# A change to a kernel

A Trainium2 kernel in raw Bass. Each change is traced through the code before it is run; then its result is given, and at the end why.

## The inputs

The reference program's inputs, by name, type and shape:

~~~text
x: float32 [3125, 256]
src: int32 [53125]
dst: int32 [53125]
edge_type_200: int32 [53125]
edge_weight: float32 [53125]
L0_gnn_Ws: float32 [4, 256, 64]
L0_gnn_bs: float32 [4, 64]
L0_gnn_aw: float32 [4, 129]
L0_gnn_ab: float32 [4]
L0_ffn_gate_w: float32 [256, 16]
L0_ffn_gate_b: float32 [16]
L0_ffn_w1: float32 [16, 256, 512]
L0_ffn_w2: float32 [16, 256, 512]
L0_ffn_w3: float32 [16, 512, 256]
L1_gnn_rel_emb: float32 [200, 256]
L1_gnn_weight_neighbor: float32 [256, 256]
L1_gnn_a: float32 [768, 1]
L1_gnn_W3: float32 [768, 768]
L1_gnn_loop_weight: float32 [256, 256]
L1_gnn_evolve_loop_weight: float32 [256, 256]
L1_ffn_attention_mask: float32 [8, 1, 1, 256]
L1_ffn_wr: float32 [256, 1]
L1_ffn_br: float32 [1]
L1_ffn_w1: float32 [256, 1024]
L1_ffn_b1: float32 [1024]
L1_ffn_w2: float32 [1024, 256]
L1_ffn_b2: float32 [256]
~~~

## The kernel

This version passes the check below. Parts that the changes do not touch are left out, as marked.

~~~python
from contextlib import ExitStack
import numpy as np
import concourse.bass as bass
from concourse import mybir
F32 = mybir.dt.float32
I32 = mybir.dt.int32
BF16 = mybir.dt.bfloat16
ALU = mybir.AluOpType
ACT = mybir.ActivationFunctionType
AX = mybir.AxisListType
P = 128
DEPTH = 4
TPG = 4
TPUS = (1, 1)
class Chain:
    def __init__(self, eng, sem):
        self.eng, self.sem, self.n, self.i, self.per = eng, sem, 0, None, 0
# ... lines 18 to 24 left out
        self.i, self.per, self.at, self.start = i, per, self.n, start
# ... lines 26 to 28 left out
def build(nc, a, out):
# ... lines 30 to 39 left out
    KD = D // P
    MT = (2 * N + NE * (P - 1)) // P
# ... lines 42 to 58 left out
    def sb(name, shape, dt=F32, c=ctx):
        return c.enter_context(nc.sbuf_tensor(name, shape, dt))
    def ps(name, shape, c):
        return c.enter_context(nc.psum_tensor(name, shape, F32))
    phase_sems = []
    def sem(name):
        phase_sems.append(nc.alloc_semaphore(name=name))
        return phase_sems[-1]
# ... lines 67 to 70 left out
    X = sb("X", [P, NT, D])
# ... lines 72 to 77 left out
    ident_b = sb("ident_b", [P, P], BF16)
# ... lines 79 to 82 left out
    before = sb("before", [P, P])
# ... lines 84 to 89 left out
    def hold(eng, name):
        eng.sem_inc(turn[name], 1)
    def ring(G, depth):
        def pipeline(eng, ahead, behind, step, besides=()):
            for s in range(-ahead, depth):
                step(s, None)
            at = 1
            for turns, beside in besides:
                with eng.Fori(at, at + turns) as q:
                    for r in range(depth):
                        step(None, (q, r))
                        beside(q, r)
                at += turns
            if at < G // depth - 1:
                with eng.Fori(at, G // depth - 1) as q:
                    for r in range(depth):
                        step(None, (q, r))
            for s in range((G // depth - 1) * depth, G + behind):
                step(s, None)
        def locate(s, dyn, shift):
            if dyn is None:
                g = s + shift
                return None if g < 0 or g >= G else (g, g // depth, g % depth)
            q, r = dyn
            return q * depth + (r + shift), q + (r + shift) // depth, (r + shift) % depth
        def back(eng, s, g, n, per=1, extra=0):
            if not isinstance(g, int) or g - n >= 0:
                eng.wait_ge(s, (g - n + 1) * per + extra)
# ... lines 118 to 137 left out
    class Dense:
# ... lines 139 to 171 left out
        def scalar_std(self, act, i, t0, n):
# ... lines 173 to 175 left out
            nc.scalar.activation(var, var, ACT.Sqrt, bias=eps[:, :], scale=1.0 / D).then_inc(self.std, 1)
# ... lines 177 to 186 left out
        def scaled(self, act, at):
# ... lines 188 to 191 left out
            nc.scalar.activation(self.xn[:, r, :], X[:, bass.ds(t, 1), :].rearrange("p a d -> p (a d)"), ACT.Identity,
                                 bias=norm_of[:, 1, bass.ds(t, 1)], scale=norm_of[:, 3, bass.ds(t, 1)])\
# ... lines 194 to 217 left out
        def run_pe(self, pe, weight):
            def step(s, dyn):
                nxt, now = (self.locate(s, dyn, d) for d in (1, 0))
                if nxt is not None:
                    self.transposes(pe, nxt)
                if now is not None:
                    self.products(pe, now, weight)
# ... lines 225 to 228 left out
        def run_dve(self, dve, use):
            def step(s, dyn):
                soon, now = (self.locate(s, dyn, d) for d in (2, 0))
                if soon is not None:
                    self.norm(dve, soon)
                if now is not None:
                    dve.wait_ge(self.product, now[0] + 1)
                    use(now)
# ... lines 237 to 293 left out
    CB = 25
# ... lines 295 to 302 left out
    TILES = 4 * P
    CHUNKS = TILES * P // CK
    assert E == EP * EC and EC % CB == 0 and N < PIECE and ROWS <= P and NBLK * NB <= 512
    UNITS = [(E + NT * (u * P - 1)) // (u * P) for u in TPUS]
    GROUPS = [-(-n * u // TPG) for n, u in zip(UNITS, TPUS)]
# ... lines 308 to 310 left out
    KINDS = (1, 2)
# ... lines 312 to 317 left out
    unumber = sb("unumber", [P, 4])
# ... lines 319 to 325 left out
    seg_d = [dram(f"edge_rows{l}", (TILES, KINDS[l] * P), BF16) for l in range(2)]
# ... lines 327 to 335 left out
    class EdgeSort:
# ... lines 337 to 458 left out
        def chunks(self, link, work):
# ... lines 460 to 464 left out
            delta, step = by_block(flat[7]), by_block(flat[5])
# ... lines 466 to 555 left out
        def row_hots(self, act, k, rows):
# ... lines 557 to 559 left out
            for c in range(ACT_HOTS):
                ins = nc.scalar.activation(at[:, c, :], iota[0:EP, 0:ROWS], ACT.Abs, scale=-1.0,
                                           bias=self.posf[:, k * CB + c:k * CB + c + 1])
            ins.then_inc(self.spaced, 1)
            act.wait_ge(self.spaced, k - FIRST_HOT + 1)
            nc.scalar.activation(at, at, ACT.Relu, scale=-1.0, bias=ones[0:EP, 0:1]).then_inc(self.row_hot, 1)
# ... lines 566 to 689 left out
    with ExitStack() as c:
# ... lines 691 to 732 left out
        with nc.Block() as block:
            @block.sync
            def _(sp):
# ... lines 736 to 744 left out
                sp.dma_start(awb[:, :, :].rearrange("p h o -> p (h o)"),
                             a["L0_gnn_aw"].rearrange("h o -> (h o)").partition_broadcast(P)).then_inc(wloaded, 16)
                sp.dma_start(biasrow[:, 0:D],
                             a["L0_gnn_bs"].rearrange("h o -> (h o)").partition_broadcast(P)).then_inc(wloaded, 16)
# ... lines 749 to 757 left out
                def store(s, dyn):
                    t, q, r = dn.locate(s, dyn, 0)
                    sp.wait_ge(fready, t + 1)
                    sp.dma_start(table0[bass.ds(t * P, P), :], frow[:, r, :]).then_inc(fstored[r], 16)
# ... lines 762 to 766 left out
            def _(pool):
# ... lines 768 to 791 left out
                g.tensor_copy(ident_b[:, :], ident[:, :]).then_inc(consts, 1)
# ... lines 793 to 802 left out
            def _(dve):
# ... lines 804 to 851 left out
                def features(at):
# ... lines 853 to 857 left out
                    v.tensor_tensor(own_f[0][:, 0, bass.ds(t, 1), :].rearrange("p a h -> p (a h)"),
# ... lines 859 to 895 left out
    end_phase()
    def edge_phase(l, c, table, width, accw, acc, heads, post):
        tag = f"e{l}_"
        tpu = TPUS[l]
        units = TPG // tpu
        rows = sb(tag + "rows", [P, DEPTH, TPG, width + (R // 2 if l else 0)], c=c)
# ... lines 902 to 912 stand in the diff
        names = ("oh_ready", "ohT_ready", "ohR_ready", "off_ready", "own_e", "own_used", "score", "weight", "payload",
                 "summed", "added", "gidx_ready", "counted", "table_done", "acc_zero", "weight_kept")
        S = {n: sem(tag + n) for n in names}
        terms = heads * 3
        seen = sb(tag + "own_of_unit", [P, terms, UNITS_L[l]], BF16, c=c)
        ownT = sb(tag + "own_turned", [NT, terms, P], BF16, c=c)
        at_tile = sb(tag + "at_tile", [NT, UNITS_L[l]], BF16, c=c)
# ... lines 920 to 926 stand in the diff
            @block.sync
            def _(sp):
                if post.get("sync"):
# ... lines 930 to 947 stand in the diff
                def step(s, dyn):
                    at = locate(s, dyn, 0)
                    if at is None:
                        return
                    g, q, r = at
                    back(pool, S["summed"], g, DEPTH)
                    pool.wait_ge(S["gidx_ready"], g + 1)
                    hold(pool, "pool")
                    for t in range(TPG):
                        pool.indirect_dma_start(
                            out=rows[:, r, t, 0:width], out_offset=None, in_=table,
                            in_offset=bass.IndirectOffsetOnAxis(ap=gidx[:, r, t:t + 1], axis=0))\
                            .then_inc(fetched[r], 16)
                pipeline(pool, 0, 0, step)
            @block.vector
            def _(dve):
# ... lines 964 to 966 left out
                v.tensor_scalar(at_tile[:, :], unit_tile[l][0:NT, 0:UNITS_L[l]], unumber[0:NT, 0:1], None, ALU.is_equal)\
# ... lines 968 to 973 left out
                for k in range(terms):
                    dve.wait_ge(own_spread, k + 1)
                    v.tensor_copy(seen[:, k, :], psO[:, 3 if k % 2 else k // 2 % 3, 0:UNITS_L[l]])\
                        .then_inc(own_kept, 1)
                dve.wait_ge(S["acc_zero"], 2)
                if post.get("bulk"):
# ... lines 980 to 995 stand in the diff
                        hold(dve, "dve")
                def tiles_of(at):
                    g, q, r = at
                    hold(dve, "dve")
                    return nc.values_load_multi_w_load_instructions(
                        unit_tile[l][0:1, bass.ds(g * units, units)], engines=[mybir.EngineType.DVE], min_val=0,
                        max_val=NT - 1, skip_runtime_bounds_check_because="starts counted up to a unit, less one")[1]
                def add(at, tiles, j):
# ... lines 1004 to 1008 left out
                    d = acc[:, bass.ds(tiles[j], 1), :].rearrange("p a w -> p (a w)")
                    v.tensor_tensor(d, d, psO[:, units * (r % (4 // units)) + j, 0:accw], ALU.add).then_inc(S["added"], 1)
                def step(s, dyn):
                    nxt, now, last = (locate(s, dyn, d) for d in (2, 0, -2))
                    if last is not None:
                        tiles = tiles_of(last)
                    for j, score in enumerate(post["score"]):
                        if now is not None:
                            score(dve, v, now, rows, psA, sc, S, fetched)
                        if last is not None and j < units:
                            add(last, tiles, j)
                    if now is not None:
                        for payload in post["payload"]:
                            payload(dve, v, now, rows, psA, sc, oh, S)
                    if nxt is not None:
                        onehots(nxt)
                    if s == GROUPS[l] and post.get("dve_after"):
                        post["dve_after"](dve)
                pipeline(dve, 2, 2, step, post.get("dve_besides", ()))
            @block.scalar
            def _(act):
                def indices(at):
                    g, q, r = at
                    if not isinstance(g, int) or g >= DEPTH:
                        act.wait_ge(fetched[r], q * (16 * TPG))
                        hold(act, "act")
                    nc.scalar.activation(gidx[:, r, :], other[l][:, bass.ds(g * TPG, TPG)], ACT.Copy)\
# ... lines 1036 to 1044 stand in the diff
                    nc.scalar.activation(ohT[:, r % 2, :, :], off_row[:, :, :], ACT.Relu, scale=-1.0, bias=ones[:, 0:1])\
                        .then_inc(S["ohT_ready"], 1)
                def step(s, dyn):
                    soon, nxt, now = (locate(s, dyn, d) for d in (3, 2, 0))
                    if now is not None:
                        post["exp"](act, now, rows, psA, sc, S)
                    if soon is not None:
                        indices(soon)
                    if nxt is not None:
                        if l:
                            turned_hots(nxt)
                        post["counts"](act, nxt, rows, oh, S)
                pipeline(act, 3, 0, step, post.get("act_besides", ()))
            @block.tensor
            def _(pe):
                per = min(4, terms)
                for k in range(terms):
                    ins = pe.matmul(psO[0:NT, k // per, k % per * P:(k % per + 1) * P],
                                    own[l][:, :, :, :].rearrange("p t h j -> p t (h j)")[:, :, k], ident_b[:, :],
                                    start=True, stop=True)
                    if k % per == per - 1:
                        ins.then_inc(own_turned, 1)
                pe.wait_ge(tile_marked, 1)
                pe.wait_ge(own_placed, terms // per)
                for k in range(terms):
                    if k >= 2:
                        pe.wait_ge(own_kept, k - 1)
# ... lines 1072 to 1090 stand in the diff
                                pe.matmul(out, ohR[:, r % 2, 0, t, :], relcol[:, 0, :], start=False, stop=False)
                                ins = pe.matmul(out, ohR[0:R - P, r % 2, 1, t, :], relcol[0:R - P, 1, :], start=False,
                                                stop=True)
                        ins.then_inc(S["own_e"], 1)
                    if last is not None:
                        g, q, r = last
                        pe.wait_ge(S["payload"], g + 1)
                        if post.get("spread"):
                            pe.wait_ge(S["weight_kept"], g + 1)
                        pe.wait_ge(S["counted" if l else "oh_ready"], g + 1)
                        for t in range(TPG):
                            u = t // tpu
                            if t % tpu == 0:
                                back(pe, S["added"], g, 4 // units, per=units, extra=u + 1 - units)
# ... lines 1105 to 1111 stand in the diff
        with ExitStack() as c:
            edge_term = sb("edge_term", [P, ST[0], H], c=c)
            awe = sb("awe", [P, H, 2 * O + 1], c=c)
            abb = sb("abb", [P, H], c=c)
            s_score, own_summed = sem("l0_score_steps"), sem("l0_own_summed")
            def l0_sync(sp, S):
                sp.dma_start(awe[:, :, :].rearrange("p h o -> p (h o)"),
                             a["L0_gnn_aw"].rearrange("h o -> (h o)").partition_broadcast(P)).then_inc(S["table_done"], 16)
                sp.dma_start(abb[:, :], a["L0_gnn_ab"].partition_broadcast(P)).then_inc(S["table_done"], 16)
# ... lines 1121 to 1131 left out
            def l0_own(dve, v, at, rows, psA, sc, S, fetched):
                g, q, r = at
                dve.wait_ge(S["own_e"], g + 1)
                v.tensor_reduce(sc[:, r % 2, :, :], psA[:, r % 2, 0:TPG * H * 3]
                                .rearrange("p (t h j) -> p t h j", t=TPG, h=H), AX.X, ALU.add).then_inc(S["own_used"], 1)
            def l0_edge(dve, v, at, rows, psA, sc, S, fetched):
                g, q, r = at
                s = sc[:, r % 2, :, :]
                dve.wait_ge(S["own_used"], g + 1)
                v.tensor_tensor(s, s, edge_term[:, bass.ds(g * TPG, TPG), :], ALU.add).then_inc(own_summed, 1)
            def l0_pair(dve, v, at, rows, psA, sc, S, fetched):
# ... lines 1143 to 1145 left out
                dve.wait_ge(fetched[r], q * (16 * TPG) + 16 * TPG)
                v.tensor_tensor(s, s, rows[:, r, :, D:D + H], ALU.add).then_inc(s_score, 1)
            def l0_clamp(dve, v, at, rows, psA, sc, S, fetched):
# ... lines 1149 to 1152 left out
            def spread(psA, r):
                return psA[:, r % 2, 3 * TPG * H:4 * TPG * H].rearrange("p (t h) -> p t h", t=TPG)
            def l0_exp(act, at, rows, psA, sc, S):
# ... lines 1156 to 1159 left out
                nc.scalar.activation(spread(psA, r), sc[:, r % 2, :, :], ACT.Exp).then_inc(S["weight"], 1)
            apart = sb("apart", [P, TPG, P], c=c)
            spaced = sem("l0_spaced")
            def l0_hot(act, at, rows, oh, S):
                g, q, r = at
                act.wait_ge(S["oh_ready"], g)
                hold(act, "act")
                for t in range(TPG):
                    ins = nc.scalar.activation(apart[:, t, :], iota[:, 0:P], ACT.Abs, scale=-1.0,
                                               bias=seg[0][:, bass.ds(g * TPG + t, 1)])
                ins.then_inc(spaced, 1)
                if not isinstance(g, int) or g >= DEPTH:
                    act.wait_ge(S["summed"], g - (DEPTH - 1))
                act.wait_ge(spaced, g + 1)
                nc.scalar.activation(oh[:, r, :, :], apart[:, :, :], ACT.Relu, scale=-1.0, bias=ones[:, 0:1])\
                    .then_inc(S["oh_ready"], 1)
            def l0_payload(dve, v, at, rows, psA, sc, oh, S):
# ... lines 1177 to 1179 left out
                v.tensor_tensor(f, f, spread(psA, r).unsqueeze(3).to_broadcast([P, TPG, H, O]), ALU.mult)\
# ... lines 1181 to 1183 left out
            HOT_TURNS, RUN_TURNS = NB // 2, NBLK // 2 + 1
            W3_TURNS = 3 * KD // 2
            assert NB % 2 == 0 and DEPTH == 4 and HOT_TURNS + RUN_TURNS + W3_TURNS <= GROUPS[0] // DEPTH - 2
            bucket_marked, block_run = sem("l1_bucket_marked"), sem("l1_block_run")
            nought = ps("nought", [P, 512], c)
            nothing = nought[0:EP, 0:1].to_broadcast([EP, NB * CB])
# ... lines 1190 to 1202 stand in the diff
                if r % 2 == 0:
                    j = (q - (HOT_TURNS + RUN_TURNS)) * 2 + r // 2
                    nc.vector.wait_ge(w3_loaded, 64)
                    hold(nc.vector, "dve")
                    row = w3r[:, bass.ds(j, 1), :].rearrange("p a n -> p (a n)")
                    nc.vector.scalar_tensor_tensor(row, row, 1.0, arow[:, :], ALU.mult, ALU.mult,
                                                   accum_out=wcol[:, bass.ds(j, 1)])
            def l1_hot(q, r):
                if r % 2 == 0:
                    b = (q - 1) * 2 + r // 2
                    hold(nc.vector, "dve")
                    nc.vector.tensor_scalar(es1.hot[:, :, bass.ds(b, 1), :].rearrange("p k a c -> p k (a c)"),
                                            keyb1[:, :].rearrange("p (k c) -> p k c", c=CB),
                                            iota[0:EP, bass.ds(b, 1)], None, ALU.is_equal).then_inc(bucket_marked, 1)
            def l1_runs(q, r):
                n = NB * CB
                if r % 2 == 0:
                    k = (q - (1 + HOT_TURNS)) * 2 + r // 2
                    nc.vector.wait_ge(bucket_marked, NB)
                    hold(nc.vector, "dve")
                    at = bass.ds(k * n, n)
                    nc.vector.tensor_tensor_scan(flat_run[0:EP, at], flat_hot[0:EP, at], nothing,
                                                 0.0, ALU.add, ALU.max).then_inc(block_run, 1)
            def l1_totals(dve):
                n = NB * CB
                at = slice((NBLK - 1) * n, NBLK * n)
                nc.vector.tensor_tensor_scan(flat_run[0:EP, at], flat_hot[0:EP, at], flat_hot[0:EP, at],
                                             0.0, ALU.add, ALU.max).then_inc(block_run, 1)
                dve.wait_ge(block_run, NBLK)
                es1.totals_of_runs()
            edge_phase(0, c, table0, A0, A0, acc0, H,
# ... lines 1234 to 1240 stand in the diff
            dn.leaving = [sem(f"ln1_stored{r}") for r in range(CH)]
            gw = sb("gw", [P, KD, NE], c=c)
            gb = sb("gb", [P, NE], c=c)
            prob = sb("prob", [P, NT, NE], c=c)
            pick = sb("pick", [P, NT, NE], c=c)
            col = sb("col", [P, 8, NT], c=c)
# ... lines 1247 to 1250 left out
            srt.unumber = sb("unumber2", [P, MT], c=c)
            zero = sb("zero", [P, 8, D], c=c)
            psE = ps("sort1_ps", [P, 3, 512], c)
# ... lines 1254 to 1275 left out
            with nc.Block() as block:
                @block.sync
                def _(sp):
                    sp.dma_start(gw[:, :, :], a["L0_ffn_gate_w"].rearrange("(j p) e -> p j e", p=P)).then_inc(gloaded, 16)
                    sp.dma_start(gb[:, :], a["L0_ffn_gate_b"].partition_broadcast(P)).then_inc(gloaded, 16)
# ... lines 1281 to 1287 left out
                    def store(s, dyn):
                        t, q, r = dn.locate(s, dyn, 0)
                        sp.wait_ge(dn.normed, t + 1)
                        sp.dma_start(token_d[bass.ds((t + 1) * P, P), :], dn.xn[:, r, :]).then_inc(dn.leaving[r], 16)
                    dn.pipeline(sp, 0, 0, store)
# ... lines 1293 to 1296 left out
                def _(pool):
                    nc.gpsimd.memset(zero[:, 0, :], 0.0).then_inc(zset, 1)
                    nc.gpsimd.iota(srt.unumber[:, :], [[1, MT]], base=0, channel_multiplier=0,
# ... lines 1300 to 1303 left out
                def _(dve):
# ... lines 1305 to 1311 left out
                    def prepare(i, j):
                        t0 = i * CH
                        at = slice(t0, t0 + CH)
# ... lines 1315 to 1400 left out
                    column, row = psE[:, 0, 0:MT], psE[:, 0, MT:2 * MT]
# ... lines 1402 to 1409 left out
                def _(act):
# ... lines 1411 to 1430 left out
                    for t in range(NT):
                        ins = nc.scalar.activation(second[:, t, :], iota_b[:, 0:P], ACT.Abs, scale=-1.0,
                                                   bias=lowf[:, t:t + 1])
                    ins.then_inc(low_spaced, 1)
                    act.wait_ge(low_spaced, 1)
                    nc.scalar.activation(second, second, ACT.Relu, scale=-1.0, bias=ones[:, 0:1]).then_inc(low_marked, 1)
# ... lines 1437 to 1460 left out
            with ExitStack() as cc:
# ... lines 1462 to 1491 left out
                xland = [sem(f"m_xland{r}") for r in range(DEPTH)]
                wland = [sem(f"m_wland{r}") for r in range(WD)]
                ystored = [sem(f"m_ystored{r}") for r in range(DEPTH)]
# ... lines 1495 to 1509 left out
                pipeline, locate, back = ring(MT, WD)
                with nc.Block() as block:
                    @block.sync
                    def _(sp):
                        def step(s, dyn):
                            t, q, r = locate(s, dyn, 0)
                            back(sp, S["h2"], t, WD)
                            hold(sp, "sp")
                            e = sp.value_load(texp[0:1, bass.ds(t, 1)], min_val=0, max_val=NE - 1)
                            for w, d in ((w1s, a["L0_ffn_w1"]), (w2s, a["L0_ffn_w2"]), (w3s, a["L0_ffn_w3"])):
                                if w is w3s:
                                    back(sp, S["y"], t, WD)
                                sp.dma_start(w[r], d[bass.ds(e, 1), :, :]
                                             .rearrange("e (j p) n -> p (e j) n", p=P)).then_inc(wland[r], 16)
# ... lines 1524 to 1527 left out
                    def _(pool):
                        for s in range(1 - DEPTH, MT + 2):
                            t = s + DEPTH - 1
                            if t < MT:
                                if t >= DEPTH:
                                    pool.wait_ge(S["turned"], t - DEPTH + 1)
                                pool.indirect_dma_start(
                                    out=xs[:, t % DEPTH, :], out_offset=None, in_=token_d,
                                    in_offset=bass.IndirectOffsetOnAxis(ap=slot_row[:, 0, t:t + 1], axis=0))\
                                    .then_inc(xland[t % DEPTH], 16)
                            if s == 0:
                                nc.gpsimd.memset(ordered1, 0.0).then_inc(cleared, 1)
                            if s >= 2:
                                t = s - 2
                                pool.wait_ge(S["y_copied"], t + 1)
                                pool.indirect_dma_start(
                                    out=chosen_d,
                                    out_offset=bass.IndirectOffsetOnAxis(ap=slot_row[:, 1, t:t + 1], axis=0),
                                    in_=ys[:, t % DEPTH, :], in_offset=None).then_inc(ystored[t % DEPTH], 16)
# ... lines 1547 to 1549 left out
                        for r in range(DEPTH):
                            pool.wait_ge(ystored[r], 16 * (MT // DEPTH))
# ... lines 1552 to 1589 left out
                    def _(act):
                        for s in range(-1, MT + 1):
# ... lines 1592 to 1604 left out
                            if s >= 1:
                                t = s - 1
                                act.wait_ge(S["y"], t + 1)
                                if t >= DEPTH:
                                    act.wait_ge(ystored[t % DEPTH], t // DEPTH * 16)
# ... lines 1610 to 1612 left out
                    def _(pe):
                        for s in range(-1, MT + 1):
                            if s + 1 < MT:
                                t = s + 1
                                pe.wait_ge(xland[t % DEPTH], t // DEPTH * 16 + 16)
# ... lines 1618 to 1652 left out
    with ExitStack() as c4:
# ... lines 1654 to 1656 left out
        with ExitStack() as c:
            wl = sb("wl", [P, KD, 2 * D], c=c)
            with ExitStack() as cc:
# ... lines 1660 to 1676 left out
                with nc.Block() as block:
                    @block.sync
                    def _(sp):
# ... lines 1680 to 1690 left out
                        def store(s, dyn):
                            t, q, r = dn.locate(s, dyn, 0)
                            sp.wait_ge(fready, t + 1)
                            sp.dma_start(table1[bass.ds(t * P, P), :], frow[:, r, :]).then_inc(fstored[r], 16)
# ... lines 1695 to 1704 left out
                    def _(dve):
# ... lines 1706 to 1725 left out
                        def mix(t, j):
                            xt, row = (m[:, t, :] for m in (X, token_rows[j]))
                            v.scalar_tensor_tensor(xt, row, wts[:, j, t:t + 1], xt, ALU.mult, ALU.add).then_inc(mixed, 1)
# ... lines 1729 to 1741 left out
                        for s in range(-LEAD, NT + 2):
                            t = s + LEAD
                            prior, last = (dn.locate(s, None, d) for d in (-2, -1))
# ... lines 1745 to 1754 left out
                            if last is not None:
                                rests(last)
# ... lines 1757 to 1771 left out
                    def _(act):
                        def step(s, dyn):
                            now, last, prior = (dn.locate(s, dyn, d) for d in (0, -1, -2))
                            if (s + 3) % CH == 0 and s + 3 < NT:
                                i = (s + 3) // CH
                                dn.scalar_std(act, i, i * CH, CH)
                            if s + 2 >= 0 and s + 2 < NT:
                                act.wait_ge(moved, (s + 2) // CH + 1)
                                dn.scaled(act, dn.locate(s, None, 2))
                            if now is not None:
                                t, q, r = now
                                if not isinstance(t, int) or t >= CH:
                                    act.wait_ge(turned_kept, t - (CH - 1))
                                    hold(act, "act")
                                dn.copy(act, now)
                            if prior is not None:
                                t, q, r = prior
                                act.wait_ge(dn.used, t + 1)
                                nc.scalar.activation(parts[:, r, 2:2 + D], rest1[:, r, :], ACT.Copy)\
                                    .then_inc(mid_ready, 1)
                            if last is not None:
                                t, q, r = last
                                act.wait_ge(dn.product, t + 1)
                                if not isinstance(t, int) or t >= CH:
                                    act.wait_ge(fstored[r], q * 16)
                                hold(act, "act")
                                nc.scalar.activation(frow[:, r, 0:1], dn.psF[:, r % 2, D:D + 1], ACT.Copy)
                                nc.scalar.activation(own_f[1][:, 0, bass.ds(t, 1), :].rearrange("p a h -> p (a h)"),
                                                     dn.psF[:, r % 2, D + 1:W1], ACT.Copy)
                                nc.scalar.activation(parts[:, r, 2 + 2 * D:T1], dn.psF[:, r % 2, 0:D], ACT.Copy)\
                                    .then_inc(high_ready, 1)
                                nc.scalar.activation(loops[:, bass.ds(t, 1), 0:D].rearrange("p a n -> p (a n)"),
                                                     dn.xT[:, r, :, :].rearrange("p j n -> p (j n)"), ACT.Copy)\
                                    .then_inc(turned_kept, 1)
                        ready_table(act, ACT.Sqrt)
                        for s in range(-3, NT + 2):
                            step(s, None)
                    @block.tensor
                    def _(pe):
# ... lines 1811 to 1822 left out
                        def step(s, dyn):
                            nxt, now = (dn.locate(s, dyn, d) for d in (1, 0))
                            if nxt is not None:
                                dn.transposes(pe, nxt)
                            if now is not None:
                                t, q, r = now
                                dn.products(pe, now, wn)
                        dn.pipeline(pe, 1, 0, step)
                end_phase()
            inverse = sb("inverse", [P, 2, TPG], c=c)
            over = sb("one_over_sum", [P, 2, TPG], c=c)
            pipeline, locate, back = ring(GROUPS[1], DEPTH)
            mine = sb("own_sum1", [P, 2, TPG], c=c)
            tail, own_summed, leaked = (sem("l1_" + n) for n in ("tail", "own_summed", "leaked"))
            away = sb("away", [P, TPG, R], BF16, c=c)
            measured = sem("l1_measured")
            def l1_counts(act, at, rows, oh, S):
# ... lines 1840 to 1842 left out
                hold(act, "act")
                for t in range(TPG):
                    ins = nc.scalar.activation(away[:, t, :], iota_b[:, :], ACT.Abs, scale=-1.0,
                                               bias=etype1[:, bass.ds(g * TPG + t, 1)])
                ins.then_inc(measured, 1)
                back(act, S["summed"], g, DEPTH)
                act.wait_ge(measured, g + 1)
                nc.scalar.activation(counts[:, :, T1:T1 + R], away[:, :, :], ACT.Relu, scale=-1.0, bias=ones[:, 0:1])\
                    .then_inc(S["counted"], 1)
# ... lines 1852 to 1858 stand in the diff
                s = sc[:, r % 2, :, :]
                dve.wait_ge(S["own_used"], g + 1)
                dve.wait_ge(fetched[r], q * (16 * TPG) + 16 * TPG)
                v.tensor_tensor(s, rows[:, r, :, 0:1], mine[:, r % 2, :].unsqueeze(2), ALU.add).then_inc(own_summed, 1)
            def l1_leak(dve, v, at, rows, psA, sc, S, fetched):
                g, q, r = at
                s = sc[:, r % 2, :, :]
                dve.wait_ge(own_summed, g + 1)
                v.scalar_tensor_tensor(s, s, 0.01, s, ALU.mult, ALU.max).then_inc(leaked, 1)
            def l1_shift(dve, v, at, rows, psA, sc, S, fetched):
# ... lines 1869 to 1872 left out
            def l1_exp(act, at, rows, psA, sc, S):
                g, q, r = at
                act.wait_ge(S["score"], g + 1)
                nc.scalar.activation(over[:, r % 2, :], sc[:, r % 2, :, 0], ACT.Exp, scale=-1.0)
                nc.scalar.activation(sc[:, r % 2, :, :], sc[:, r % 2, :, :], ACT.Exp).then_inc(S["weight"], 1)
            def l1_inverse(dve, v, at, rows, psA, sc, oh, S):
# ... lines 1879 to 1883 left out
            def l1_share(dve, v, at, rows, psA, sc, oh, S):
                g, q, r = at
                dve.wait_ge(tail, g + 1)
                hold(dve, "dve")
                for t in range(TPG):
                    ins = v.tensor_scalar(oh[:, r, t, :], iota_b[:, 0:P], seg[1][:, bass.ds(g * TPG + t, 1)],
                                          inverse[:, r % 2, t:t + 1], ALU.is_equal, ALU.mult)
                ins.then_inc(S["payload"], 1)
            psL = ps("psL", [P, 512], c)
            staged = sb("turned_tile", [P, KD, P], c=c)
            staged_ready, looped, loop_kept = sem("l1_staged"), sem("l1_looped"), sem("l1_loop_kept")
            def l1_act_beside(q, r):
                act = nc.scalar
                tile = loops[:, bass.ds(q - 1, 1), :].rearrange("p a n -> p (a n)")
                if r == 0:
                    hold(act, "act")
                    act.activation(staged[:, :, :].rearrange("p j n -> p (j n)"), tile[:, 0:D], ACT.Copy)\
                        .then_inc(staged_ready, 1)
                if r == 2:
                    act.wait_ge(looped, q)
                    hold(act, "act")
                    act.activation(tile, psL[:, :], ACT.Copy).then_inc(loop_kept, 1)
            def l1_pe_beside(q, r):
                pe = nc.tensor
                if r == 1:
# ... lines 1909 to 1912 left out
                    pe.matmul(psL[:, D:2 * D], ident[:, :], X[:, bass.ds(q - 1, 1), :].rearrange("p a d -> p (a d)"),
# ... lines 1914 to 1917 left out
            def l1_product(pe, out, oh, rows, r, t, start, stop):
                lhs, row = oh[:, r, t, :], rows[:, r, t, :].bitcast(BF16)
                pe.matmul(out[:, 0:A1], lhs, row[:, 2 + 2 * D:T1 + R], start=start, stop=False)
                pe.matmul(out[:, 0:D], lhs, row[:, 2:2 + D], start=False, stop=False)
                return pe.matmul(out[:, 0:D], lhs, row[:, 2 + D:2 + 2 * D], start=False, stop=stop)
            edge_phase(1, c, table1, T1 // 2, A1, acc1, 1,
                       dict(counts=l1_counts, score=(l1_own, l1_pair, l1_leak, l1_shift), exp=l1_exp,
                            payload=(l1_inverse, l1_share), product=l1_product,
                            sync=l1_sync, act_besides=((NT, l1_act_beside),), pe_besides=((NT, l1_pe_beside),)))
        with ExitStack() as c:
# ... lines 1928 to 1931 left out
            psC = ps("psC", [P, 2, 512], c)
            psG = ps("psG", [P, 2, 512], c)
# ... lines 1934 to 1936 left out
            pipeline, locate, back = by_tiles
            with nc.Block() as block:
                @block.vector
                def _(dve):
                    v = nc.vector
                    link = Chain(dve, chain).link
                    def update(s, dyn):
                        t, q, r = locate(s, dyn, 0)
                        b = r % 2
                        at = bass.ds(t, 1)
# ... lines 1947 to 1949 left out
                        hold(dve, "dve")
# ... lines 1951 to 1953 left out
                        if not isinstance(t, int) or t >= 1:
                            dve.wait_ge(updated, t)
                            hold(dve, "dve")
# ... lines 1957 to 1960 left out
                    pipeline(dve, 0, 0, update)
# ... lines 1962 to 1964 left out
                def _(act):
                    def step(s, dyn):
                        soon, nxt = (locate(s, dyn, d) for d in (2, 1))
                        if nxt is not None:
                            t, q, r = nxt
                            act.wait_ge(cturned, t + 1)
                            back(act, gsum, t, CH)
                            nc.scalar.activation(cntT[:, r, 0, :], psC[:, r % 2, 0:P], ACT.Copy)
                            nc.scalar.activation(cntT[0:R - P, r, 1, :], psC[0:R - P, r % 2, P:2 * P], ACT.Copy)\
                                .then_inc(ccopied, 1)
                            act.wait_ge(cready, t + 1)
                            hold(act, "act")
                            nc.scalar.activation(deg[:, 1, bass.ds(t, 1)], deg[:, 0, bass.ds(t, 1)], ACT.Sign)\
                                .then_inc(received, 1)
                        if soon is not None:
                            t, q, r = soon
                            back(act, cturned, t, CH)
                            hold(act, "act")
                            nc.scalar.activation(cnt[:, r, :],
                                                 acc1[:, bass.ds(t, 1), D:A1].rearrange("p a w -> p (a w)"),
                                                 ACT.Copy, accum_out=deg[:, 0, bass.ds(t, 1)]).then_inc(cready, 1)
                    pipeline(act, 2, 0, step)
                @block.tensor
                def _(pe):
                    def step(s, dyn):
                        nxt, now = (locate(s, dyn, d) for d in (1, 0))
                        if nxt is not None:
                            t, q, r = nxt
                            pe.wait_ge(cready, t + 1)
                            bank(pe, ccopied, nxt)
                            pe.transpose(psC[:, r % 2, 0:P], cnt[:, r, 0:P], ident[:, :])
                            pe.transpose(psC[0:R - P, r % 2, P:2 * P], cnt[:, r, P:R], ident[:, :])\
                                .then_inc(cturned, 1)
                        if now is not None:
                            t, q, r = now
                            pe.wait_ge(ccopied, t + 1)
                            bank(pe, added, now)
                            pe.matmul(psG[:, r % 2, 0:D], cntT[:, r, 0, :], relW[:, 0, :], start=True, stop=False)
                            pe.matmul(psG[:, r % 2, 0:D], cntT[0:R - P, r, 1, :], relW[0:R - P, 1, :], start=False,
                                      stop=True).then_inc(gsum, 1)
                    pipeline(pe, 1, 0, step)
            end_phase()
    with ExitStack() as c:
# ... lines 2008 to 2064 left out
        with nc.Block() as block:
            @block.sync
            def _(sp):
                sp.dma_start(wrb[:, :], a["L1_ffn_wr"].rearrange("d o -> (d o)").partition_broadcast(P)).then_inc(wloaded, 16)
                sp.dma_start(brc[:, :], a["L1_ffn_br"].partition_broadcast(P)).then_inc(wloaded, 16)
# ... lines 2070 to 2073 left out
                sp.dma_start(b2[:, :], a["L1_ffn_b2"].partition_broadcast(P)).then_inc(xland, 16)
# ... lines 2075 to 2117 left out
            def _(dve):
# ... lines 2119 to 2174 left out
                v.tensor_scalar(alive, here, way[:, :], 0.0, ALU.subtract, ALU.is_equal).then_inc(marked, 1)
# ... lines 2176 to 2204 left out
                for i in range(NCH):
                    at = slice(i * CH, (i + 1) * CH)
                    v.tensor_tensor(low_hot[:, at, :], placei[:, 1, at].unsqueeze(2).to_broadcast([P, CH, P]),
                                    iota[:, 0:P].unsqueeze(1).to_broadcast([P, CH, P]), ALU.is_equal).then_inc(slotted, 1)
# ... lines 2209 to 2224 left out
            def _(act):
# ... lines 2226 to 2228 left out
                for t in range(NT - OWN_Z):
                    nc.scalar.activation(Z[:, t, 0:D], X[:, t, :], ACT.Identity, bias=norm_of[:, 1, t:t + 1],
                                         scale=norm_of[:, 3, t:t + 1]).then_inc(zready, 1)
# ... lines 2232 to 2239 left out
                for i, tiles in enumerate(chunks):
                    half = len(tiles) * P // 2
                    after = list(chunks[i + 1]) if i + 1 < len(chunks) else []
                    for n in range(NH):
# ... lines 2244 to 2247 left out
                        nc.scalar.activation(hid[:, i % 2, m, h * half:(h + 1) * half], psHid[:, h, 0:half],
                                             ACT.Gelu_apprx_tanh, bias=b1[:, m:m + 1]).then_inc(gelu, 1)
# ... lines 2250 to 2322 left out
~~~

## The check

Each version is built for the chip and then run in the instruction-level simulator with its race detector on. The run must end, and the outputs must be finite and agree with the reference within bounds. A version can fail by a data race, a semaphore race, a deadlock, NaN or inf, wrong values, a read of memory that it has not written, or a refusal by the build. The simulator fills memory that was never written with NaN and refuses most reads of bytes that still belong to an earlier tile. The race detector takes semaphore waits and drains, with what follows from them, as order. Queue order serves between TensorE's matmuls and transposes, except in the row-tile case below; on another engine it does not order a compute instruction's write after an earlier compute instruction's read, whatever the distance. It also counts as data races, when nothing orders them, two engines on one PSUM bank and 32-partition quadrant, reads included; two matmuls from different row tiles of one tiling mode into one bank and quadrant; and two Pool instructions in which different Q7 cores both read or both write the same 16 partitions, the cores being counted from each operand's start partition. A wait on an engine's compute instruction covers its earlier compute instructions. Most reads of SBUF or PSUM bytes last written under another tensor's name are refused, padding included.

## Change 1, to the kernel above

~~~diff
--- before.py
+++ after.py
@@ -902,11 +902,14 @@
         gidx = sb(tag + "gidx", [P, DEPTH, TPG], I32, c=c)
         kinds = KINDS[l]
         oh = sb(tag + "oh", [P, DEPTH, TPG, P], BF16 if l else F32, c=c)
-        erow = sb(tag + "edge_row", [P, DEPTH, TPG, kinds, P], BF16, c=c)
+        edge_rows = sb(tag + "edge_rows", [GROUPS[l], TPG, kinds, P], BF16, c=c)
+        row = ps(tag + "row", [P, kinds, 512], c)
+        spread_ready, rows_loaded = (sem(tag + n) for n in ("row_spread", "edge_rows_loaded"))
         ohR = sb(tag + "relation_hot", [P, 2, 2, TPG, P], BF16, c=c) if l else None
         ohT = sb(tag + "ohT", [P, 2, TPG, P], BF16, c=c)
         off_row = sb(tag + "off_row", [P, TPG, P], BF16, c=c) if l else None
-        psA = ps(tag + "psA", [P, 2, 512], c)
+        psA = ps(tag + "psA", [P, 1 if l else 2, 512], c)
+        own_banks = 1 if l else 2
         sc = sb(tag + "sc", [P, 2, TPG, heads], c=c) if l else \
             psA[:, :, 256:256 + TPG * heads].rearrange("p b (t h) -> p b t h", t=TPG)
         psO = ps(tag + "psO", [P, 4, 512], c)
@@ -920,7 +923,6 @@
         own_turned, own_placed, own_spread, own_kept, tile_marked = (
             sem(tag + n) for n in ("own_turned", "own_placed", "own_spread", "own_kept", "tile_marked"))
         fetched = [sem(tag + f"rows_landed{r}") for r in range(DEPTH)]
-        row_landed = [sem(tag + f"edge_row_landed{r}") for r in range(DEPTH)]
         chain = sem(tag + "chain")
         pipeline, locate, back = ring(GROUPS[l], DEPTH)
         with nc.Block() as block:
@@ -930,18 +932,10 @@
                     post["sync"](sp, S)
                 else:
                     sp.wait_ge(S["acc_zero"], 2)
-                def step(s, dyn):
-                    at = locate(s, dyn, 0)
-                    if at is None:
-                        return
-                    g, q, r = at
-                    back(sp, S["ohT_ready"], g, DEPTH)
-                    if l:
-                        back(sp, S["ohR_ready"], g, DEPTH)
-                    sp.dma_start(erow[:, r, :, :, :].rearrange("p t k e -> p (t k e)"),
-                                 seg_d[l][bass.ds(g * TPG, TPG), :].rearrange("t w -> (t w)").partition_broadcast(P))\
-                        .then_inc(row_landed[r], 16)
-                pipeline(sp, 0, 0, step, post.get("sync_besides", ()))
+                sp.dma_start(edge_rows[:, :, :, :].rearrange("g t k e -> g t (k e)"),
+                             seg_d[l][0:GROUPS[l] * TPG, :].rearrange("(g t) w -> g t w", t=TPG)).then_inc(rows_loaded, 16)
+                if post.get("sync_after"):
+                    post["sync_after"]()
             @block.gpsimd
             def _(pool):
                 nc.gpsimd.memset(acc[:, NT // 2:, :], 0.0).then_inc(S["acc_zero"], 1)
@@ -980,16 +974,17 @@
                     post["bulk"](dve, S, link)
                 def onehots(at):
                     g, q, r = at
-                    dve.wait_ge(row_landed[r], q * 16 + 16)
+                    dve.wait_ge(spread_ready, g + 1)
                     back(dve, S["own_e"], g, 2)
                     hold(dve, "dve")
                     if l:
                         for k, n in ((0, P), (1, R - P)):
-                            ins = v.tensor_scalar(ohR[0:n, r % 2, k, :, :], erow[0:n, r, :, 1, :],
+                            ins = v.tensor_scalar(ohR[0:n, r % 2, k, :, :], row[0:n, 1, :].rearrange("p (t e) -> p t e", t=TPG),
                                                   unumber[0:n, k:k + 1], None, ALU.is_equal)
                         ins.then_inc(S["ohR_ready"], 1)
                     else:
-                        v.tensor_scalar(ohT[:, r % 2, :, :], erow[:, r, :, 0, :], unumber[:, 0:1], None, ALU.is_equal)\
+                        v.tensor_scalar(ohT[:, r % 2, :, :], row[:, 0, :].rearrange("p (t e) -> p t e", t=TPG),
+                                        unumber[:, 0:1], None, ALU.is_equal)\
                             .then_inc(S["ohT_ready"], 1)
                     if l:
                         back(dve, S["summed"], g, DEPTH)
@@ -1036,9 +1031,9 @@
                         .then_inc(S["gidx_ready"], 1)
                 def turned_hots(at):
                     g, q, r = at
-                    act.wait_ge(row_landed[r], q * 16 + 16)
+                    act.wait_ge(spread_ready, g + 1)
                     act.wait_ge(S["ohT_ready"], g)
-                    nc.scalar.activation(off_row[:, :, :], erow[:, r, :, 0, :], ACT.Abs, scale=-1.0, bias=unumber[:, 0:1])\
+                    nc.scalar.activation(off_row[:, :, :], row[:, 0, :].rearrange("p (t e) -> p t e", t=TPG), ACT.Abs, scale=-1.0, bias=unumber[:, 0:1])\
                         .then_inc(S["off_ready"], 1)
                     back(act, S["own_e"], g, 2)
                     act.wait_ge(S["off_ready"], g + 1)
@@ -1072,19 +1067,32 @@
                     pe.matmul(psO[:, 3 if k % 2 else k // 2 % 3, 0:UNITS_L[l]], ownT[:, k, :], at_tile[:, :],
                               start=True, stop=True).then_inc(own_spread, 1)
                 pe.wait_ge(own_kept, terms)
+                pe.wait_ge(rows_loaded, 16)
+                def spread_row(at):
+                    g, q, r = at
+                    back(pe, S["ohT_ready"], g, 1)
+                    if l:
+                        back(pe, S["ohR_ready"], g, 1)
+                    hold(pe, "pe")
+                    choose = ident_b[0:GROUPS[l], bass.ds(g, 1)].to_broadcast([GROUPS[l], P])
+                    for k in range(kinds):
+                        ins = pe.matmul(row[:, k, :], choose, edge_rows[:, :, k, :], start=True, stop=True)
+                    ins.then_inc(spread_ready, 1)
                 def step(s, dyn):
-                    nxt, last = (locate(s, dyn, d) for d in (1, -1))
+                    soon, nxt, last = (locate(s, dyn, d) for d in (2, 1, -1))
+                    if soon is not None:
+                        spread_row(soon)
                     if nxt is not None:
                         g, q, r = nxt
                         pe.wait_ge(S["ohT_ready"], g + 1)
                         if l:
                             pe.wait_ge(S["ohR_ready"], g + 1)
-                        back(pe, S["own_used"], g, 2)
+                        back(pe, S["own_used"], g, own_banks)
                         if post.get("spread"):
                             back(pe, S["payload"], g, 2)
                         hold(pe, "pe")
                         for t in range(TPG):
-                            out = psA[:, r % 2, t * 3 * heads:(t + 1) * 3 * heads]
+                            out = psA[:, r % own_banks, t * 3 * heads:(t + 1) * 3 * heads]
                             ins = pe.matmul(out, ohT[:, r % 2, t, :], seen[:, :, bass.ds(g * units + t // tpu, 1)]
                                             .rearrange("p k a -> p (k a)"), start=True, stop=(l == 0))
                             if l:
@@ -1105,7 +1113,7 @@
                             ins = post["product"](pe, psO[:, units * (r % (4 // units)) + u, :], oh, rows, r, t,
                                                   t % tpu == 0, t % tpu == tpu - 1)
                         ins.then_inc(S["summed"], 1)
-                pipeline(pe, 1, 1, step, post.get("pe_besides", ()))
+                pipeline(pe, 2, 1, step, post.get("pe_besides", ()))
         end_phase()
     with ExitStack() as c2:
         acc0 = sb("acc0", [P, NT, A0], c=c2)
@@ -1190,13 +1198,12 @@
             w3r = sb("w3_rows", [P, 3 * KD, 3 * D], c=c)
             arow = sb("a_row", [P, 3 * D], c=c)
             w3_loaded = sem("l1_w3_loaded")
-            def l1_w3_load(q, r):
+            def l1_w3_load():
                 sp = nc.sync
-                if r == 0:
-                    sp.dma_start(arow[:, :], a["L1_gnn_a"].rearrange("n o -> (n o)").partition_broadcast(P))\
-                        .then_inc(w3_loaded, 16)
-                else:
-                    at = slice((r - 1) * KD, r * KD)
+                sp.dma_start(arow[:, :], a["L1_gnn_a"].rearrange("n o -> (n o)").partition_broadcast(P))\
+                    .then_inc(w3_loaded, 16)
+                for j in range(3):
+                    at = slice(j * KD, (j + 1) * KD)
                     sp.dma_start(w3r[:, at, :], a["L1_gnn_W3"].rearrange("(j p) n -> p j n", p=P)[:, at, :])\
                         .then_inc(w3_loaded, 16)
             def l1_w3_sums(q, r):
@@ -1234,7 +1241,7 @@
                        dict(sync=l0_sync, bulk=l0_bulk, counts=l0_hot, score=(l0_own, l0_edge, l0_pair, l0_clamp), exp=l0_exp,
                             payload=(l0_payload,), spread=True, product=l0_product,
                             dve_besides=((HOT_TURNS, l1_hot), (RUN_TURNS - 1, l1_runs), (W3_TURNS, l1_w3_sums)),
-                            sync_besides=((1, l1_w3_load),), dve_after=l1_totals))
+                            sync_after=l1_w3_load, dve_after=l1_totals))
         with ExitStack() as c:
             XN = sb("XN", [P, NT, D], c=c)
             dn = Dense("ln1", c, NE)
@@ -1852,7 +1859,7 @@
             def l1_own(dve, v, at, rows, psA, sc, S, fetched):
                 g, q, r = at
                 dve.wait_ge(S["own_e"], g + 1)
-                v.tensor_reduce(mine[:, r % 2, :], psA[:, r % 2, 0:TPG * 3].rearrange("p (t j) -> p t j", t=TPG),
+                v.tensor_reduce(mine[:, r % 2, :], psA[:, 0, 0:TPG * 3].rearrange("p (t j) -> p t j", t=TPG),
                                 AX.X, ALU.add).then_inc(S["own_used"], 1)
             def l1_pair(dve, v, at, rows, psA, sc, S, fetched):
                 g, q, r = at
~~~

### Trace

1. The hunks in order.
- Allocation: the `erow` ring goes. New are SBUF `edge_rows` [GROUPS[l], TPG, kinds, P] bf16, PSUM `row` [P, kinds, 512], and semaphores `spread_ready`, `rows_loaded`. `psA` has 1 bank for l=1 and 2 for l=0 (`own_banks`).
- `row_landed[r]` is removed.
- Sync: the per-group broadcast DMA loop becomes one DMA of `seg_d[l][0:GROUPS[l]*TPG]` into `edge_rows`, then `sync_after`.
- DVE `onehots`: waits on `spread_ready` g+1, reads `row[:,1]` (l=1) or `row[:,0]` (l=0).
- ACT `turned_hots`: waits on `spread_ready`, reads `row[:,0]`.
- PE: new `spread_row` two groups ahead; `own_used` depth and `psA` index use `own_banks`; the pipeline lead goes from 1 to 2.
- `l1_w3_load` issues four DMAs at once, passed as `sync_after`.
- `l1_own` reads `psA[:, 0]`.

2. PSUM banks. The Trainium skill, "PSUM — Partial Sum Buffer", gives 8 banks of 512 fp32 per partition. For l=0: `row` 1 + `psA` 2 + `psO` 4 + `nought` 1 = 8. For l=1: `row` 2 + `psA` 1 + `psO` 4 + `psL` 1 = 8. Both fit exactly by the printed lines. Whether another PSUM tensor is live from the left-out lines cannot be seen. SBUF shrinks: `erow` took 4·4·kinds·128·2 bytes per partition, and `edge_rows` takes a quarter of that.

3. The `edge_rows` DMA. The partition count is GROUPS[l]. `seg_d` has TILES = 512 rows and TPG = 4, so the slice stays within 128 groups. The old loop read rows g·4..g·4+3 for g < GROUPS, the same range, so nothing new in DRAM is read. PE waits `rows_loaded` ≥ 16 before any `spread_row`, and one DMA alone increments it.

4. Is the new matmul legal? The line is `pe.matmul(row[:, k, :], choose, edge_rows[:, :, k, :], start=True, stop=True)`.
- The moving operand is [G, 4, 128] bf16, 512 columns, and the output is one bank.
- The stationary operand is `choose = ident_b[0:GROUPS[l], bass.ds(g, 1)].to_broadcast([GROUPS[l], P])`.
- In `pipeline(pe, 2, 1, ...)` steps s = -2..3 are static, with g = 0..5. The middle steps run in `eng.Fori`, where `locate` returns `q * depth + (r + shift)`, so g is a register value.
- The assert `HOT_TURNS + RUN_TURNS + W3_TURNS <= GROUPS[0] // DEPTH - 2` and `pe_besides=((NT, l1_pe_beside),)` show that these loops exist.
- So the stationary operand has a register-held start and a column step of 0.

The printed PE code with a dynamic `bass.ds` puts it on the moving side: `seen[:, :, bass.ds(g * units + t // tpu, 1)]` and `X[:, bass.ds(q - 1, 1), :]`. The stationary operands are indexed statically: `ohT[:, r % 2, t, :]`, `ident`. `l1_act_beside` copies the dynamically indexed `tile[:, 0:D]` into the fixed `staged` tile, which `staged_ready` hands on. The lines that use `staged` on PE are left out. The copy fits a weight load that needs a fixed address, but it does not prove it.

The Trainium skill, "TensorE: Matmul & The Clock Gate", says that a separate LDWEIGHTS loads the stationary operand, and it gives fast weight load a column step range from -1,023 to 1,024, which contains 0. On a register-held weight address the Trainium skill does not say. This operand form is new and stays open as a risk at build time.

5. Values, if built. Column g of the identity repeated over 128 columns gives out[m, n] = `edge_rows[g, n]` on every partition. bf16 times 1 is exact in fp32. All G partitions are written by the DMA. If any row of `seg_d` held NaN, the zero weights would spread it, but those rows were read before too. The view "p (t e) -> p t e" matches the order of `edge_rows[:, :, k, :]`.

6. `row` ordering, l=0. At s=-2 PE writes g=0 with no wait and `spread_ready` becomes 1. DVE waits for 1, reads bank 0, and `ohT_ready` becomes 1. At s=-1 `back(pe, S["ohT_ready"], 1, 1)` waits for (1-1+1) = 1, so the overwrite follows the read. For g=10 the wait is 10, the read of group 9. ACT skips `turned_hots` under `if l`, which leaves one reader of the bank.

7. `row` ordering, l=1. ACT reads bank 0 and DVE reads bank 1, so the two engines are on separate banks. PE waits `ohT_ready` ≥ g, incremented by ACT's Relu of g-1, which comes after `act.wait_ge(S["off_ready"], g + 1)` on the Abs that read `row`. PE also waits `ohR_ready` ≥ g, carried by the second `tensor_scalar`, which covers the first. `spread_ready` rides on the k=1 matmul and covers k=0. Both directions are closed by waits.

8. Row tiles. With GROUPS ≤ 64 the matmul is a smaller tile, but it always starts at partition 0 and owns its banks. No second row tile writes them.

9. Deadlock, step s=5.
- PE: `spread_row(7)` needs `ohT_ready` 7, the one-hots of group 6, made in DVE/ACT step 4. Then own(6) needs `ohT_ready` 7 and `own_used`. Then product(4) needs `payload` 5, from DVE step 4.
- DVE step 5: score(5) needs `own_e` 6 (PE step 4). add(3) needs `summed` 4 (PE step 4). onehots(7) needs `spread_ready` 8 (start of PE step 5) and `own_e` 6.
- For l=1 own(6) waits `own_used` ≥ 6, from `l1_own(5)`, the first thing in DVE step 5, which needs only PE step 4.
- ACT step 5: exp(5) needs DVE score(5); `turned_hots(7)` needs `spread_ready` 8.

Every wait points to an earlier step or an earlier place in the same step. In the last steps `soon` is None once s+2 ≥ G. In the loop the largest s is (G//4-1)·4-1, so g+2 stays below G.

10. Single-bank `psA`, l=1. PE writes own(g) after `own_used` ≥ g, and DVE reads after `own_e` ≥ g+1. `sc` is in SBUF for l=1, and `l1_exp` reads only `sc`. The first matmul per t has start=True and the next two accumulate before t+1 begins, so cleared bits do no harm. For l=0 `own_banks` = 2 reproduces the old indices.

11. Removed waits. The sync waits on `ohT_ready` and `ohR_ready` guarded only `erow`. The four w3 DMAs sum to 64, `nc.vector.wait_ge(w3_loaded, 64)` waits for the full count, and `w3r` and `arow` have no earlier user in the printed lines. Whether they reuse bytes of an earlier tensor is not traced here, and `end_phase` is left out.

12. Weighing. The semaphores, banks and values close on printed lines: the riskiest access for a race is the overwrite of `row`, closed by `back(pe, S["ohT_ready"], g, 1)` and the `ohR_ready` wait. Two points remain, both met at build time and so before any run. The first is the stationary operand `choose` with a register offset and zero step. The second is a PSUM budget of exactly 8 banks. The first is the larger. The kernel's staging through `staged` suggests that dynamic weights were avoided, though no printed line states the rule. The forecast is a refusal by the build, with a pass as the next most likely outcome.

Verdict before the run: the build refuses it (chance of passing: 36 in 100).

### Result

The version passed the check. It also gave the right result on a Trainium2 chip.

## Why change 1 passed

A near version failed with a data race:

~~~text
PsumBankConflict: PSUM bank conflict (core 0): PE WRITE(e1_psA) and the earlier DVE READ(e1_psA) both use PSUM bank 3, partitions 0-31, and nothing orders them: the earlier instruction is DVE instruction #2303 and engine PE is only synchronized with DVE instructions through #2302.
Prior Instruction I-12374 : DVE TensorReduce wait:S[e1_own_e]>=1 out=[dt.float32@own_sum1_set:[[8, 128], [1, 4]]] in=[dt.float32@e1_psA_set:[[512, 128], [3, 4], [1, 3]]] op=AluOpType.add axis=AxisListType.X  update:S[e1_own_used]++1
[cut]
~~~

From that version to this one (the hunks that bear on the fault; 2 others are left out):

~~~diff
--- before.py
+++ after.py
@@ -909,6 +909,6 @@
         ohT = sb(tag + "ohT", [P, 2, TPG, P], BF16, c=c)
         off_row = sb(tag + "off_row", [P, TPG, P], BF16, c=c) if l else None
-        psA = ps(tag + "psA", [P, 1, 512], c)[:, 0, :].rearrange("p (b n) -> p b n", b=2) if l else \
-            ps(tag + "psA", [P, 2, 512], c)
+        psA = ps(tag + "psA", [P, 1 if l else 2, 512], c)
+        own_banks = 1 if l else 2
         sc = sb(tag + "sc", [P, 2, TPG, heads], c=c) if l else \
             psA[:, :, 256:256 + TPG * heads].rearrange("p b (t h) -> p b t h", t=TPG)
@@ -1086,10 +1088,10 @@
                         if l:
                             pe.wait_ge(S["ohR_ready"], g + 1)
-                        back(pe, S["own_used"], g, 2)
+                        back(pe, S["own_used"], g, own_banks)
                         if post.get("spread"):
                             back(pe, S["payload"], g, 2)
                         hold(pe, "pe")
                         for t in range(TPG):
-                            out = psA[:, r % 2, t * 3 * heads:(t + 1) * 3 * heads]
+                            out = psA[:, r % own_banks, t * 3 * heads:(t + 1) * 3 * heads]
                             ins = pe.matmul(out, ohT[:, r % 2, t, :], seen[:, :, bass.ds(g * units + t // tpu, 1)]
                                             .rearrange("p k a -> p (k a)"), start=True, stop=(l == 0))
@@ -1860,5 +1860,5 @@
                 g, q, r = at
                 dve.wait_ge(S["own_e"], g + 1)
-                v.tensor_reduce(mine[:, r % 2, :], psA[:, r % 2, 0:TPG * 3].rearrange("p (t j) -> p t j", t=TPG),
+                v.tensor_reduce(mine[:, r % 2, :], psA[:, 0, 0:TPG * 3].rearrange("p (t j) -> p t j", t=TPG),
                                 AX.X, ALU.add).then_inc(S["own_used"], 1)
             def l1_pair(dve, v, at, rows, psA, sc, S, fetched):
~~~

The place most at risk is `psA` for l=1. `row` takes 2 PSUM banks, so `psA` shrank to one (2 + 1 + 4 + 1 = 8 among the printed tensors). PE writes group g there and `l1_own` reads it on DVE. The line that holds it is `back(pe, S["own_used"], g, own_banks)` with `own_banks` = 1: the write of g waits for `own_used` ≥ g, the reduce of g-1. The reduce itself waits for `own_e` ≥ g+1.

The near version cut one bank into halves with `rearrange("p (b n) -> p b n", b=2)` and kept depth 2. Group 1 then had no `own_used` wait, since `back` skips when g - 2 < 0. The message names that pair: DVE TensorReduce I-12374 waits on `e1_own_e` ≥ 1, so it is group 0. The PE write to `e1_psA` is group 1, since group 0 precedes the read through `own_e` and group 2 waits for `own_used` ≥ 1. It is synchronized only through DVE #2302, and the read is #2303, both in bank 3.

The deciding rule stands in the message and in the Trainium skill, "PSUM — Partial Sum Buffer": two engines collide per bank and 32-partition quadrant, even on disjoint columns. `choose` was accepted by the build, and the chip run gave the right result.

The trace in hindsight. The counts recount correctly: the banks in step 2, the waits in steps 6, 7 and 9, and step 10, which closed the real risk. The error lies in step 12; step 4 only left the risk open. Step 12 also named the overwrite of `row` as the riskiest access for a race, while the race in the near version was on the single-bank `psA`. Step 4 found no rule against `choose` and wrote "On a register-held weight address the Trainium skill does not say". It also granted that the `staged` copy "does not prove it". Step 12 still leaned on "staging through `staged` suggests that dynamic weights were avoided" and forecast a refusal.

That assumed a limit of the builder from a copy whose consumer is left out. The other printed evidence showed no such limit: a column step of 0 lies inside the cited range, and PE already took register offsets on `seen` and `X`, though both are moving operands. With every printed wait closed and no stated rule broken, a pass was the supported forecast. Step 12's second doubt also fell: 8 banks of 8 fits, and the build accepted it.

To carry over. When a double-buffered PSUM tile shrinks to one bank, check that the writer's wait on the reader drops to depth 1, because halves of one bank that share a 32-partition quadrant still collide between two engines when nothing orders them. A refusal by the build should be forecast only from a stated rule; here a stationary operand with a register offset and zero step built and ran.
